# A change to a kernel

A Trainium2 kernel in raw Bass for eight cores. Each change is traced through the code before it is run; then its result is given, and at the end why.

## The inputs

From the reference program:

~~~python
kernel_name = 'mk_dlrm_tower_d1_rec_r8_507c0c'
~~~

The reference program's inputs, by name, type and shape, before any split over the cores:

~~~text
r_dense_x: float32 [2048, 128]
ids: int32 [2048, 26]
tbl_0: float32 [1000, 128]
tbl_1: float32 [1250, 128]
tbl_2: float32 [125000, 128]
tbl_3: float32 [1250, 128]
tbl_4: float32 [1000, 128]
tbl_5: float32 [1250, 128]
tbl_6: float32 [12500, 128]
tbl_7: float32 [1250, 128]
tbl_8: float32 [12500, 128]
tbl_9: float32 [12500, 128]
tbl_10: float32 [12500, 128]
tbl_11: float32 [12500, 128]
tbl_12: float32 [1000, 128]
tbl_13: float32 [1250, 128]
tbl_14: float32 [12500, 128]
tbl_15: float32 [1250, 128]
tbl_16: float32 [1250, 128]
tbl_17: float32 [1000, 128]
tbl_18: float32 [1000, 128]
tbl_19: float32 [12500, 128]
tbl_20: float32 [12500, 128]
tbl_21: float32 [1000, 128]
tbl_22: float32 [1250, 128]
tbl_23: float32 [1250, 128]
tbl_24: float32 [1250, 128]
tbl_25: float32 [1000, 128]
W_top1: float32 [479, 512]
b_top1: float32 [512]
W_top2: float32 [512, 256]
b_top2: float32 [256]
W_top3: float32 [256, 1]
~~~

## The kernel

This version passes the check below.

~~~python
from contextlib import ExitStack
import concourse.bass as bass
from concourse import mybir
F32 = mybir.dt.float32
F32R = mybir.dt.float32r
F16 = mybir.dt.float16
I32 = mybir.dt.int32
ALU = mybir.AluOpType
ACT = mybir.ActivationFunctionType
P = 128
NCORES = 8
NTILE = 2
BLK = NTILE * P
H1, H2 = 512, 256
NH1, NH2 = H1 // P, H2 // P
ROWS = (1000, 1250, 125000, 1250, 1000, 1250, 12500, 1250, 12500, 12500, 12500, 12500, 1000,
        1250, 12500, 1250, 1250, 1000, 1000, 12500, 12500, 1000, 1250, 1250, 1250, 1000)
NF = len(ROWS)
NHOT = 10
HOT = sorted(range(NF), key=lambda f: (ROWS[f], f))[:NHOT]
COLD = [f for f in range(NF) if f not in HOT]
NCOLD = len(COLD)
ORDER = [NF] + COLD + HOT
PITCH = 32
NCH = [-(-ROWS[f] // P) for f in HOT]
CH0 = [sum(NCH[:t]) for t in range(NHOT + 1)]
LOADS = [[0], [1], [2, 3, 4], [5, 6, 7], [8, 9]]
LOAD_OF = {t: n for n, ts in enumerate(LOADS) for t in ts}
PAIR = 2
NPAIR_HOT = NHOT // PAIR
assert NHOT % PAIR == 0
NSPLIT = 3
SPLIT_CH = max(NCH)
NPLACE = 2
PER_BANK = 4
NGROUP = NCOLD // PER_BANK
assert NCOLD % PER_BANK == 0
QUAD = 32
NQ = P // QUAD
SLOT = 64
PER_ZBANK = 512 // SLOT
NZBANK = QUAD // PER_ZBANK
NPART = 2
PART = QUAD // NPART
DOTS = NF
assert 2 * DOTS <= SLOT
NDIRECT = 4
FIRST_DIRECT = NF + 1 - NQ * NDIRECT
NREST = FIRST_DIRECT - 1
assert NREST * NREST <= P
REST, DENSE = NDIRECT, NDIRECT + 1
NSTEP = NDIRECT + 2
NPAIR = NF * (NF + 1) // 2
def direct_feature(j, k):
    return FIRST_DIRECT + NDIRECT * j + k
EARLY = [("O", 0), ("O", 1), ("T", 0, 0), ("O", 2), ("T", 0, 1), ("O", 3), ("T", 0, 2), ("O", 4), ("O", 5),
         ("T", 0, 3), ("O", 6), ("T", 1, 0), ("O", 7), ("T", 1, 1), ("O", 8), ("O", 9)]
LATE = [("T", 1, 2), ("T", 1, 3)]
FILLS = EARLY + LATE
NEARLY = len(EARLY)
FILL_OF = [FILLS.index(("O", t)) for t in range(NHOT)]
ONES_ROW, SIGN_ROW = NHOT, 32
SPREAD_ROWS = SIGN_ROW + NHOT
assert ONES_ROW < SIGN_ROW
def members(g):
    return range(PER_BANK * g, PER_BANK * (g + 1))
def pair_tables(j):
    return range(PAIR * j, PAIR * (j + 1))
def hot_runs(j):
    runs, at = [], 0
    for c in range(max(NCH[t] for t in pair_tables(j))):
        ts = [t for t in pair_tables(j) if c < NCH[t]]
        runs.append((c, ts, at))
        at += len(ts)
    return runs
def cols(s):
    return slice(P * s, P * (s + 1))
def laid_out(**widths):
    at, parts = 0, {}
    for name, width in widths.items():
        parts[name] = slice(at, at + width)
        at += width
    return parts, at
EARLY_PARTS, EARLY_WIDTH = laid_out(ident=P, dense_t=BLK)
WEIGHT_PARTS, WEIGHT_WIDTH = laid_out(w1=NSTEP * H1 - H1, w2=NH1 * H2, w3=NH2, b1=NH1, b2=NH2, w1_dense=H1)
SPREAD_PARTS, SPREAD_WIDTH = laid_out(ids=BLK + 2, weights=NHOT * P // 2)
def last_fill(s):
    return max(n for n, f in enumerate(FILLS) if f[0] == "O" or f[1] == s) + 1
def build(nc, d, cold_tables, out):
    with ExitStack() as ctx:
        def sb(name, shape, dt=F32):
            return ctx.enter_context(nc.sbuf_tensor(name, shape, dt))
        def psum(name):
            return ctx.enter_context(nc.psum_tensor(name, [P, 512], F32))
        def sem(name):
            return ctx.enter_context(nc.semaphore(name))
        ids_lim = sb("ids_lim", [P, NTILE + 2, NCOLD], I32)
        ids_neg = sb("ids_neg", [P, NTILE, NCOLD], I32)
        ids_ok = sb("ids_ok", [P, NTILE, NCOLD], I32)
        hot_load = sb("hot_load_sb", [SPREAD_ROWS, SPREAD_WIDTH], I32)
        hot_lim = hot_load[0:NHOT, SPREAD_PARTS["ids"]]
        spread = hot_load[:, SPREAD_PARTS["weights"]].bitcast(F16).rearrange("r (t p) -> r t p", p=P)
        hot_ids = sb("hot_ids", [SPREAD_ROWS, BLK], F16)
        behind = sb("behind", [P, NHOT, BLK], F16)
        emb = [sb(f"emb{s}", [P, NCOLD, P]) for s in range(NTILE)]
        embT = sb("embT", [P, BLK, PITCH])
        raw = sb("raw", [P, CH0[NHOT], P])
        tab_hi = [sb(f"tab_hi{k}", [P, SPLIT_CH, P], F32R) for k in range(NSPLIT)]
        tab_lo = [sb(f"tab_lo{k}", [P, SPLIT_CH, P], F32R) for k in range(NSPLIT)]
        hot = [sb(f"hot{k}", [P, BLK * max(sum(NCH[t] for t in pair_tables(j)) for j in range(k, NPAIR_HOT, NPLACE))],
                  F32R) for k in range(NPLACE)]
        rest = [emb[s][0:NREST, 0:NREST, :] for s in range(NTILE)]
        early_sb = sb("early_sb", [P, EARLY_WIDTH])
        ident_sb, dense_t = (early_sb[:, EARLY_PARTS[name]] for name in ("ident", "dense_t"))
        z = sb("z", [P, DENSE, BLK])
        weights_sb = sb("weights_sb", [P, WEIGHT_WIDTH])
        w1_sb, w2_sb, w3_sb, b1_sb, b2_sb, w1_dense = (weights_sb[:, WEIGHT_PARTS[name]] for name in
                                                       ("w1", "w2", "w3", "b1", "b2", "w1_dense"))
        w1_sb = w1_sb.rearrange("p (k h) -> p k h", h=H1)
        w2_sb = w2_sb.rearrange("p (m h) -> p m h", h=H2)
        h1 = sb("h1", [P, NH1, BLK])
        h2 = sb("h2", [P, NH2, BLK])
        y = sb("y", [1, BLK])
        tp = [psum(f"tp{k}") for k in range(2)]
        hp = [psum(f"hp{k}") for k in range(2)]
        dots = ctx.enter_context(nc.psum_tensor("dots", [P, QUAD, SLOT], F32))
        zp = [dots[:, PER_ZBANK * k:PER_ZBANK * (k + 1), :].rearrange("p i g -> p (i g)") for k in range(NZBANK)]
        spread_bank = zp + [hp[1]]
        assert NPAIR_HOT <= len(spread_bank)
        def fill_bank(n):
            return (tp + hp)[n % 4] if n < NEARLY else tp[n % 2]
        def layer_bank(s, m):
            return ((hp + tp)[m] if s == 0 else zp[m])[:, 0:P]
        def second_bank(s, n):
            return (hp, tp)[s][n][:, 0:P]
        def out_bank(s):
            return (hp, tp)[s][0][0:1, 0:P]
        def dot_slots(i0, n):
            return dots[:, i0:i0 + n, 0:2 * DOTS].rearrange("p i (e g) -> p i e g", g=DOTS)
        ids_in = sem("ids_in")
        hot_in = sem("hot_in")
        early_in = sem("early_in")
        weights_in = sem("weights_in")
        tables_in = [sem(f"tables_in{n}") for n in range(len(LOADS))]
        dense_put = sem("dense_put")
        pad_zero = sem("pad_zero")
        hot_cleared = sem("hot_cleared")
        clamped = sem("clamped")
        hot_clamped = sem("hot_clamped")
        ids_spread = sem("ids_spread")
        behind_ready = sem("behind_ready")
        table_hi = sem("table_hi")
        table_lo = sem("table_lo")
        hot_made = sem("hot_made")
        gathered = [[sem(f"gathered{s}_{g}") for g in range(NGROUP)] for s in range(NTILE)]
        filled = sem("filled")
        emptied = sem("emptied")
        interacted = [sem(f"interacted{s}") for s in range(NTILE)]
        dots_by_vector = [sem(f"dots_by_vector{s}") for s in range(NTILE)]
        dots_by_scalar = [sem(f"dots_by_scalar{s}") for s in range(NTILE)]
        rest_by_vector = [sem(f"rest_by_vector{s}") for s in range(NTILE)]
        rest_by_scalar = [sem(f"rest_by_scalar{s}") for s in range(NTILE)]
        rest_in = [sem(f"rest_in{s}") for s in range(NTILE)]
        h1_full = [sem(f"h1_full{s}") for s in range(NTILE)]
        h1_ready = [sem(f"h1_ready{s}") for s in range(NTILE)]
        h2_full = [sem(f"h2_full{s}") for s in range(NTILE)]
        h2_ready = [sem(f"h2_ready{s}") for s in range(NTILE)]
        y_full = [sem(f"y_full{s}") for s in range(NTILE)]
        y_ready = sem("y_ready")
        stored = sem("stored")
        def hot_chunk(t, c):
            j = t // PAIR
            at = next(at + ts.index(t) for chunk, ts, at in hot_runs(j) if chunk == c)
            return hot[j % NPLACE][:, BLK * at:BLK * (at + 1)]
        def raw_of(t):
            return raw[:, CH0[t]:CH0[t + 1], :]
        block = ctx.enter_context(nc.Block())
        @block.sync
        def _(sp):
            def load_tables(n):
                chunks = slice(CH0[LOADS[n][0]], CH0[LOADS[n][-1] + 1])
                sp.dma_start(raw[:, chunks, :], d["hot_tables"][:, chunks, :]).then_inc(tables_in[n], 16)
            sp.dma_start(ids_lim[:], d["ids_cold"]).then_inc(ids_in, 16)
            load_tables(0)
            load_tables(1)
            sp.dma_start(early_sb[:], d["early"]).then_inc(early_in, 16)
            for n in range(2, len(LOADS)):
                load_tables(n)
            sp.dma_start(weights_sb[:], d["weights"]).then_inc(weights_in, 16)
            for s in range(NTILE):
                sp.wait_ge(rest_by_vector[s], NPART)
                sp.wait_ge(rest_by_scalar[s], NPART)
                sp.dma_start(z[0:NREST * NREST, REST, cols(s)], rest[s]).then_inc(rest_in[s], 16)
            sp.wait_ge(y_ready, NTILE)
            sp.dma_start(out, y[:]).then_inc(stored, 16)
            sp.wait_ge(stored, 16)
        @block.gpsimd
        def _(pool):
            nc.gpsimd.memset(embT[:, :, NF + 1:PITCH], 0.0).then_inc(pad_zero, 1)
            pool.wait_ge(clamped, 3)
            for s in range(NTILE):
                for n in range(NCOLD):
                    nc.gpsimd.indirect_dma_start(
                        emb[s][:, n, :], None, cold_tables[n],
                        bass.IndirectOffsetOnAxis(ids_ok[:, s, n:n + 1], 0),
                    ).then_inc(gathered[s][n // PER_BANK], 16)
        def place(copy, s, part, quadrants, rest_done, direct_done):
            for c in quadrants:
                row = QUAD * c + PART * part
                last = copy(rest[s][:, :, row:row + PART],
                            dot_slots(PART * part, PART)[QUAD * c:QUAD * c + NREST, :, c % 2, 0:NREST
                                                         ].rearrange("a i b -> a b i"))
            last.then_inc(rest_done, 1)
            for c in quadrants:
                row = P * s + QUAD * c + PART * part
                for j in range(NQ):
                    b = direct_feature(j, 0) - 1
                    last = copy(z[QUAD * j:QUAD * (j + 1), 0:NDIRECT, row:row + PART],
                                dot_slots(PART * part, PART)[QUAD * c:QUAD * (c + 1), :, c % 2, b:b + NDIRECT
                                                             ].rearrange("a i b -> a b i"))
            last.then_inc(direct_done, 1)
        @block.scalar
        def _(act):
            act.dma_start(hot_load[:], d["hot_load"]).then_inc(hot_in, 16)
            def keep_behind(j):
                act.wait_ge(ids_spread, j + 1)
                nc.scalar.copy(behind[:, PAIR * j:PAIR * (j + 1), :],
                               spread_bank[j][:].rearrange("p (t b) -> p t b", b=BLK)).then_inc(behind_ready, 1)
            def make_high(t):
                act.wait_ge(tables_in[LOAD_OF[t]], 16)
                if t >= NSPLIT:
                    act.wait_ge(filled, FILL_OF[t - NSPLIT] + 1)
                nc.scalar.copy(tab_hi[t % NSPLIT][:, 0:NCH[t], :], raw_of(t)).then_inc(table_hi, 1)
            def empty(n):
                act.wait_ge(filled, n + 1)
                bank = fill_bank(n)
                if FILLS[n][0] == "O":
                    nc.scalar.copy(embT[:, :, 1 + NCOLD + FILLS[n][1]], bank[:, 0:BLK]).then_inc(emptied, 1)
                else:
                    _, s, g = FILLS[n]
                    m = members(g)
                    nc.scalar.copy(embT[:, cols(s), 1 + m[0]:2 + m[-1]].rearrange("d b f -> d f b"),
                                   bank[:, 0:P * len(m)].rearrange("d (f b) -> d f b", b=P)).then_inc(emptied, 1)
            def place_dots(s, part):
                act.wait_ge(interacted[s], part + 1)
                place(nc.scalar.copy, s, part, (2, 3), rest_by_scalar[s], dots_by_scalar[s])
            def relu_first(s, m):
                act.wait_ge(h1_full[s], m + 1)
                nc.scalar.activation(h1[:, m, cols(s)], layer_bank(s, m), ACT.Relu, bias=b1_sb[:, m:m + 1]
                                     ).then_inc(h1_ready[s], 1)
            def relu_second(s):
                for n in range(NH2):
                    act.wait_ge(h2_full[s], n + 1)
                    nc.scalar.activation(h2[:, n, cols(s)], second_bank(s, n), ACT.Relu, bias=b2_sb[:, n:n + 1]
                                         ).then_inc(h2_ready[s], 1)
            def output(s):
                act.wait_ge(y_full[s], 1)
                nc.scalar.copy(y[:, cols(s)], out_bank(s)).then_inc(y_ready, 1)
            for j in range(NPAIR_HOT):
                keep_behind(j)
            rounded = 0
            for n in range(NEARLY):
                while rounded < min(NHOT, NSPLIT) and FILL_OF[rounded] - 1 <= n:
                    make_high(rounded)
                    rounded += 1
                empty(n)
                if rounded >= NSPLIT and rounded < NHOT and n >= FILL_OF[rounded - NSPLIT]:
                    make_high(rounded)
                    rounded += 1
            for part in range(NPART):
                place_dots(0, part)
            for n in range(NEARLY, len(FILLS)):
                empty(n)
            for part in range(NPART):
                place_dots(1, part)
            act.wait_ge(weights_in, 16)
            for m in range(NH1):
                relu_first(0, m)
            for m in range(NH1):
                relu_first(1, m)
                if m == 1:
                    relu_second(0)
            output(0)
            relu_second(1)
            output(1)
        @block.vector
        def _(dve):
            nc.vector.memset(hot_ids[:], 1.0).then_inc(hot_cleared, 1)
            dve.wait_ge(ids_in, 16)
            ids_raw = ids_lim[:, 0:NTILE, :]
            rows, top = (ids_lim[:, NTILE + k:NTILE + k + 1, :].broadcast_to([P, NTILE, NCOLD]) for k in range(2))
            nc.vector.scalar_tensor_tensor(out=ids_neg[:], in0=ids_raw, scalar=0, in1=rows,
                                           op0=ALU.is_lt, op1=ALU.mult).then_inc(clamped, 1)
            dve.wait_ge(clamped, 1)
            nc.vector.tensor_tensor(ids_neg[:], ids_raw, ids_neg[:], ALU.add).then_inc(clamped, 1)
            dve.wait_ge(clamped, 2)
            nc.vector.scalar_tensor_tensor(out=ids_ok[:], in0=ids_neg[:], scalar=0, in1=top,
                                           op0=ALU.max, op1=ALU.min).then_inc(clamped, 1)
            dve.wait_ge(hot_in, 16)
            dve.wait_ge(hot_cleared, 1)
            hot_raw, hot_least, hot_top = hot_lim[:, 0:BLK], hot_lim[:, BLK:BLK + 1], hot_lim[:, BLK + 1:BLK + 2]
            nc.vector.tensor_scalar(hot_ids[0:NHOT, :], hot_raw, hot_least, hot_top, ALU.max, ALU.min)
            nc.vector.tensor_scalar(hot_ids[SIGN_ROW:SPREAD_ROWS, :], hot_raw, 0, None, ALU.is_lt
                                    ).then_inc(hot_clamped, 1)
            def make_hot(j):
                dve.wait_ge(behind_ready, j + 1)
                if j >= NPLACE:
                    dve.wait_ge(filled, FILL_OF[PAIR * (j - NPLACE) + PAIR - 1] + 1)
                for c, ts, at in hot_runs(j):
                    last = nc.vector.tensor_scalar(
                        hot[j % NPLACE][:, BLK * at:BLK * (at + len(ts))].rearrange("p (t b) -> p t b", b=BLK),
                        behind[:, ts[0]:ts[-1] + 1, :], float(c), None, ALU.is_equal)
                last.then_inc(hot_made, 1)
            def make_low(t):
                dve.wait_ge(table_hi, t + 1)
                if t >= NSPLIT:
                    dve.wait_ge(filled, FILL_OF[t - NSPLIT] + 1)
                half = NCH[t] // 2
                for c in (slice(0, half), slice(half, NCH[t])):
                    last = nc.vector.tensor_tensor(tab_lo[t % NSPLIT][:, c, :], raw_of(t)[:, c, :],
                                                   tab_hi[t % NSPLIT][:, c, :].bitcast(F32), ALU.subtract)
                last.then_inc(table_lo, 1)
            for j in range(NPAIR_HOT):
                make_hot(j)
                if j == 1:
                    dve.wait_ge(early_in, 16)
                    for s in range(NTILE):
                        nc.vector.tensor_copy(embT[:, cols(s), 0].rearrange("d (h i e) -> d h e i", h=2, e=2),
                                              dense_t[:, cols(s)].rearrange("d (h e i) -> d h e i", h=2, e=2)
                                              ).then_inc(dense_put, 1)
                for t in pair_tables(j):
                    make_low(t)
            for s in range(NTILE):
                for part in range(NPART):
                    dve.wait_ge(interacted[s], part + 1)
                    place(nc.vector.tensor_copy, s, part, (0, 1), rest_by_vector[s], dots_by_vector[s])
        @block.tensor
        def _(pe):
            pe.wait_ge(hot_in, 16)
            pe.wait_ge(hot_clamped, 1)
            for t in range(NHOT):
                j, k = divmod(t, PAIR)
                last = nc.tensor.matmul(spread_bank[j][:, BLK * k:BLK * (k + 1)], spread[:, t, :], hot_ids[:],
                                        start=True, stop=True)
                if k == PAIR - 1:
                    last.then_inc(ids_spread, 1)
            def fill(n):
                bank = fill_bank(n)
                if FILLS[n][0] == "O":
                    t = FILLS[n][1]
                    pe.wait_ge(hot_made, t // PAIR + 1)
                    pe.wait_ge(table_lo, t + 1)
                else:
                    _, s, g = FILLS[n]
                    pe.wait_ge(gathered[s][g], 16 * PER_BANK)
                before = [e for e in range(n) if fill_bank(e) is bank]
                if before:
                    pe.wait_ge(emptied, before[-1] + 1)
                if FILLS[n][0] == "O":
                    for c in range(NCH[t]):
                        nc.tensor.matmul(bank[:, 0:BLK], tab_hi[t % NSPLIT][:, c, :], hot_chunk(t, c),
                                         start=(c == 0), stop=False)
                        last = nc.tensor.matmul(bank[:, 0:BLK], tab_lo[t % NSPLIT][:, c, :], hot_chunk(t, c),
                                                start=False, stop=(c == NCH[t] - 1))
                else:
                    for k, m in enumerate(members(g)):
                        last = nc.tensor.transpose(bank[:, P * k:P * (k + 1)], emb[s][:, m, :], ident_sb)
                last.then_inc(filled, 1)
            def interact(s, part):
                if part == 0:
                    pe.wait_ge(emptied, last_fill(s))
                    pe.wait_ge(dense_put, s + 1)
                if s > 0:
                    pe.wait_ge(dots_by_vector[s - 1], part + 1)
                    pe.wait_ge(dots_by_scalar[s - 1], part + 1)
                for i in range(PART * part, PART * (part + 1)):
                    for h in range(2):
                        b = P * s + 2 * QUAD * h + 2 * i
                        last = nc.tensor.matmul(
                            dot_slots(i, 1)[2 * QUAD * h:2 * QUAD * (h + 1), 0, :, :],
                            embT[:, b:b + 2, :].rearrange("d e f -> d (e f)"), embT[:, b:b + 2, 1:NF + 1],
                            start=True, stop=True)
                last.then_inc(interacted[s], 1)
            def first_layer(s, m):
                columns = slice(P * m, P * (m + 1))
                nc.tensor.matmul(layer_bank(s, m), w1_dense[:, columns], dense_t[:, cols(s)], start=True, stop=False)
                for k in range(NDIRECT):
                    nc.tensor.matmul(layer_bank(s, m), w1_sb[:, k, columns], z[:, k, cols(s)],
                                     start=False, stop=False)
                pe.wait_ge(rest_in[s], 16)
                nc.tensor.matmul(layer_bank(s, m), w1_sb[0:NREST * NREST, REST, columns],
                                 z[0:NREST * NREST, REST, cols(s)], start=False, stop=True).then_inc(h1_full[s], 1)
            def second_layer(s):
                for n in range(NH2):
                    for m in range(NH1):
                        pe.wait_ge(h1_ready[s], m + 1)
                        last = nc.tensor.matmul(second_bank(s, n), w2_sb[:, m, P * n:P * (n + 1)], h1[:, m, cols(s)],
                                                start=(m == 0), stop=(m == NH1 - 1))
                    last.then_inc(h2_full[s], 1)
            def output(s):
                pe.wait_ge(h2_ready[s], NH2)
                for n in range(NH2):
                    last = nc.tensor.matmul(out_bank(s), w3_sb[:, n:n + 1], h2[:, n, cols(s)],
                                            start=(n == 0), stop=(n == NH2 - 1))
                last.then_inc(y_full[s], 1)
            pe.wait_ge(early_in, 16)
            for n in range(NEARLY):
                if n == 3:
                    pe.wait_ge(behind_ready, NPAIR_HOT)
                fill(n)
            pe.wait_ge(pad_zero, 1)
            for part in range(NPART):
                interact(0, part)
            for n in range(NEARLY, len(FILLS)):
                fill(n)
            for part in range(NPART):
                interact(1, part)
            pe.wait_ge(weights_in, 16)
            for m in range(NH1):
                first_layer(0, m)
            pe.wait_ge(dots_by_vector[1], NPART)
            pe.wait_ge(dots_by_scalar[1], NPART)
            first_layer(1, 0)
            first_layer(1, 1)
            second_layer(0)
            first_layer(1, 2)
            output(0)
            first_layer(1, 3)
            second_layer(1)
            output(1)
def pair_row(f, g):
    return f * (2 * NF + 1 - f) // 2 + g - f - 1
def kernel(**inputs):
    import numpy as np
    import concourse.bacc as bacc
    from concourse.bass_utils import run_bass_kernel_spmd
    ids = np.asarray(inputs["ids"])
    dense = np.asarray(inputs["r_dense_x"])
    batch = ids.shape[0]
    assert batch == NCORES * BLK
    w1 = np.asarray(inputs["W_top1"])
    w1_laid = np.zeros((DENSE, P, H1), w1.dtype)
    for j in range(NQ):
        for k in range(NDIRECT):
            b = direct_feature(j, k)
            for a in range(b):
                w1_laid[k, QUAD * j + a] = w1[pair_row(*sorted((ORDER[a], ORDER[b])))]
    for b in range(1, NREST + 1):
        for a in range(b):
            w1_laid[REST, NREST * a + b - 1] = w1[pair_row(*sorted((ORDER[a], ORDER[b])))]
    spread = np.zeros((SPREAD_ROWS, NHOT, P), np.float16)
    for t in range(NHOT):
        spread[t, t] = 1
        spread[ONES_ROW, t] = -NCH[t] * np.arange(P)
        spread[SIGN_ROW + t, t] = ROWS[HOT[t]]
    limit = np.broadcast_to(np.array([[ROWS[f] for f in COLD], [ROWS[f] - 1 for f in COLD]], np.int32), (P, 2, NCOLD))
    hot_limit = np.array([[-ROWS[f], ROWS[f] - 1] for f in HOT], np.int32)
    def whole(parts, width, **arrays):
        laid = np.zeros((P, width), np.float32)
        for name, part in parts.items():
            if name in arrays:
                laid[:, part] = arrays[name]
        return laid
    hot_tables = np.zeros((P, CH0[NHOT], P), np.float32)
    for t, f in enumerate(HOT):
        padded = np.zeros((P * NCH[t], P), np.float32)
        padded[:ROWS[f]] = inputs[f"tbl_{f}"]
        hot_tables[:, CH0[t]:CH0[t + 1]] = padded.reshape(P, NCH[t], P)
    same = {
        "hot_tables": hot_tables,
        "weights": whole(
            WEIGHT_PARTS, WEIGHT_WIDTH,
            w1=w1_laid.transpose(1, 0, 2).reshape(P, -1), w1_dense=w1[NPAIR:],
            w2=np.asarray(inputs["W_top2"]).reshape(NH1, P, H2).transpose(1, 0, 2).reshape(P, -1),
            w3=np.asarray(inputs["W_top3"]).reshape(NH2, P).T,
            b1=np.asarray(inputs["b_top1"]).reshape(NH1, P).T, b2=np.asarray(inputs["b_top2"]).reshape(NH2, P).T),
    }
    for f in COLD:
        same[f"tbl_{f}"] = np.ascontiguousarray(inputs[f"tbl_{f}"])
    in_maps = []
    for core in range(NCORES):
        mine = slice(BLK * core, BLK * (core + 1))
        cold = ids[mine][:, COLD].reshape(NTILE, P, NCOLD).transpose(1, 0, 2)
        hot_load = np.zeros((SPREAD_ROWS, SPREAD_WIDTH), np.int32)
        hot_load[0:NHOT, SPREAD_PARTS["ids"]] = np.concatenate([ids[mine][:, HOT].T, hot_limit], axis=1)
        hot_load[:, SPREAD_PARTS["weights"]] = spread.reshape(SPREAD_ROWS, -1).view(np.int32)
        dense_t = dense[mine].reshape(NTILE, 2, QUAD, 2, P).transpose(4, 0, 1, 3, 2).reshape(P, BLK)
        in_maps.append({
            "ids_cold": np.ascontiguousarray(np.concatenate([cold, limit], axis=1)),
            "hot_load": hot_load,
            "early": whole(EARLY_PARTS, EARLY_WIDTH, ident=np.eye(P), dense_t=dense_t),
            **same,
        })
    nc = bacc.Bacc("TRN2", target_bir_lowering=False, num_devices=NCORES)
    d = {name: nc.dram_tensor(name, a.shape, mybir.dt.from_np(a.dtype), kind="ExternalInput").ap()
         for name, a in in_maps[0].items()}
    out = nc.dram_tensor("out", (1, BLK), F32, kind="ExternalOutput").ap()
    build(nc, d, [d[f"tbl_{f}"] for f in COLD], out)
    r = run_bass_kernel_spmd(nc, in_maps, core_ids=list(range(NCORES)))
    outs = [r.results[core]["out"].reshape(NTILE, 2, 2, QUAD).transpose(0, 1, 3, 2) for core in range(NCORES)]
    return np.concatenate([o.reshape(BLK, 1) for o in outs], axis=0)
~~~

## The check

Each version is built for the chip and then run in the instruction-level simulator with its race detector on. The run must end, and the outputs must be finite and agree with the reference within bounds. A version can fail by a data race, a semaphore race, a deadlock, NaN or inf, wrong values, a read of memory that it has not written, or a refusal by the build. The simulator fills memory that was never written with NaN and refuses most reads of bytes that still belong to an earlier tile. The race detector takes semaphore waits and drains, with what follows from them, as order. Queue order serves between TensorE's matmuls and transposes, except in the row-tile case below; on another engine it does not order a compute instruction's write after an earlier compute instruction's read, whatever the distance. It also counts as data races, when nothing orders them, two engines on one PSUM bank and 32-partition quadrant, reads included; two matmuls from different row tiles of one tiling mode into one bank and quadrant; and two Pool instructions in which different Q7 cores both read or both write the same 16 partitions, the cores being counted from each operand's start partition. A wait on an engine's compute instruction covers its earlier compute instructions. Most reads of SBUF or PSUM bytes last written under another tensor's name are refused, padding included.

## Change 1, to the kernel above

~~~diff
--- before.py
+++ after.py
@@ -30,6 +30,8 @@
 NPAIR_HOT = NHOT // PAIR
 assert NHOT % PAIR == 0
 NSPLIT = 3
+LOW_BY_POOL = {5: 8, 9: 16}
+LOW_BY_VECTOR = [t for t in range(NHOT) if t not in LOW_BY_POOL]
 SPLIT_CH = max(NCH)
 NPLACE = 2
 PER_BANK = 4
@@ -53,6 +55,8 @@
 NPAIR = NF * (NF + 1) // 2
 def direct_feature(j, k):
     return FIRST_DIRECT + NDIRECT * j + k
+PADS_OF_TILE = 4
+PAD_BEHIND = [{1: 0, 3: 1, 5: 2, 7: 3}, {26: 0, 27: 1, 28: 2, 29: 3}]
 EARLY = [("O", 0), ("O", 1), ("T", 0, 0), ("O", 2), ("T", 0, 1), ("O", 3), ("T", 0, 2), ("O", 4), ("O", 5),
          ("T", 0, 3), ("O", 6), ("T", 1, 0), ("O", 7), ("T", 1, 1), ("O", 8), ("O", 9)]
 LATE = [("T", 1, 2), ("T", 1, 3)]
@@ -130,11 +134,11 @@
         def fill_bank(n):
             return (tp + hp)[n % 4] if n < NEARLY else tp[n % 2]
         def layer_bank(s, m):
-            return ((hp + tp)[m] if s == 0 else zp[m])[:, 0:P]
+            return (hp[m % 2] if s == 0 else zp[m])[:, 0:P]
         def second_bank(s, n):
-            return (hp, tp)[s][n][:, 0:P]
+            return (tp, hp)[s][n][:, 0:P]
         def out_bank(s):
-            return (hp, tp)[s][0][0:1, 0:P]
+            return (tp, hp)[s][0][0:1, 0:P]
         def dot_slots(i0, n):
             return dots[:, i0:i0 + n, 0:2 * DOTS].rearrange("p i (e g) -> p i e g", g=DOTS)
         ids_in = sem("ids_in")
@@ -151,6 +155,7 @@
         behind_ready = sem("behind_ready")
         table_hi = sem("table_hi")
         table_lo = sem("table_lo")
+        low_by_pool = {t: sem(f"low_by_pool{t}") for t in LOW_BY_POOL}
         hot_made = sem("hot_made")
         gathered = [[sem(f"gathered{s}_{g}") for g in range(NGROUP)] for s in range(NTILE)]
         filled = sem("filled")
@@ -196,7 +201,20 @@
             sp.wait_ge(stored, 16)
         @block.gpsimd
         def _(pool):
-            nc.gpsimd.memset(embT[:, :, NF + 1:PITCH], 0.0).then_inc(pad_zero, 1)
+            def behind_gather(i):
+                for s in range(NTILE):
+                    if i in PAD_BEHIND[s]:
+                        size = P // PADS_OF_TILE
+                        b = P * s + size * PAD_BEHIND[s][i]
+                        nc.gpsimd.memset(embT[:, b:b + size, NF + 1:PITCH], 0.0).then_inc(pad_zero, 1)
+                for t, first in LOW_BY_POOL.items():
+                    c = i - first
+                    if 0 <= c < NCH[t]:
+                        if c == 0:
+                            pool.wait_ge(table_hi, t + 1)
+                        nc.gpsimd.tensor_tensor(
+                            tab_lo[t % NSPLIT][:, c, :], raw_of(t)[:, c, :],
+                            tab_hi[t % NSPLIT][:, c, :].bitcast(F32), ALU.subtract).then_inc(low_by_pool[t], 1)
             pool.wait_ge(clamped, 3)
             for s in range(NTILE):
                 for n in range(NCOLD):
@@ -204,6 +222,7 @@
                         emb[s][:, n, :], None, cold_tables[n],
                         bass.IndirectOffsetOnAxis(ids_ok[:, s, n:n + 1], 0),
                     ).then_inc(gathered[s][n // PER_BANK], 16)
+                    behind_gather(s * NCOLD + n)
         def place(copy, s, part, quadrants, rest_done, direct_done):
             for c in quadrants:
                 row = QUAD * c + PART * part
@@ -269,18 +288,20 @@
                     rounded += 1
             for part in range(NPART):
                 place_dots(0, part)
-            for n in range(NEARLY, len(FILLS)):
-                empty(n)
+            empty(NEARLY)
+            act.wait_ge(weights_in, 16)
+            relu_first(0, 0)
+            relu_first(0, 1)
+            empty(NEARLY + 1)
+            relu_first(0, 2)
+            relu_first(0, 3)
             for part in range(NPART):
                 place_dots(1, part)
-            act.wait_ge(weights_in, 16)
-            for m in range(NH1):
-                relu_first(0, m)
-            for m in range(NH1):
+            relu_second(0)
+            relu_first(1, 0)
+            output(0)
+            for m in range(1, NH1):
                 relu_first(1, m)
-                if m == 1:
-                    relu_second(0)
-            output(0)
             relu_second(1)
             output(1)
         @block.vector
@@ -329,7 +350,8 @@
                                               dense_t[:, cols(s)].rearrange("d (h e i) -> d h e i", h=2, e=2)
                                               ).then_inc(dense_put, 1)
                 for t in pair_tables(j):
-                    make_low(t)
+                    if t not in LOW_BY_POOL:
+                        make_low(t)
             for s in range(NTILE):
                 for part in range(NPART):
                     dve.wait_ge(interacted[s], part + 1)
@@ -349,7 +371,10 @@
                 if FILLS[n][0] == "O":
                     t = FILLS[n][1]
                     pe.wait_ge(hot_made, t // PAIR + 1)
-                    pe.wait_ge(table_lo, t + 1)
+                    if t in LOW_BY_POOL:
+                        pe.wait_ge(low_by_pool[t], NCH[t])
+                    else:
+                        pe.wait_ge(table_lo, LOW_BY_VECTOR.index(t) + 1)
                 else:
                     _, s, g = FILLS[n]
                     pe.wait_ge(gathered[s][g], 16 * PER_BANK)
@@ -370,6 +395,7 @@
                 if part == 0:
                     pe.wait_ge(emptied, last_fill(s))
                     pe.wait_ge(dense_put, s + 1)
+                    pe.wait_ge(pad_zero, PADS_OF_TILE * (s + 1))
                 if s > 0:
                     pe.wait_ge(dots_by_vector[s - 1], part + 1)
                     pe.wait_ge(dots_by_scalar[s - 1], part + 1)
@@ -383,6 +409,8 @@
                 last.then_inc(interacted[s], 1)
             def first_layer(s, m):
                 columns = slice(P * m, P * (m + 1))
+                if s == 0 and m >= 2:
+                    pe.wait_ge(h1_ready[0], m - 1)
                 nc.tensor.matmul(layer_bank(s, m), w1_dense[:, columns], dense_t[:, cols(s)], start=True, stop=False)
                 for k in range(NDIRECT):
                     nc.tensor.matmul(layer_bank(s, m), w1_sb[:, k, columns], z[:, k, cols(s)],
@@ -408,24 +436,26 @@
                 if n == 3:
                     pe.wait_ge(behind_ready, NPAIR_HOT)
                 fill(n)
-            pe.wait_ge(pad_zero, 1)
             for part in range(NPART):
                 interact(0, part)
-            for n in range(NEARLY, len(FILLS)):
-                fill(n)
+            fill(NEARLY)
+            pe.wait_ge(weights_in, 16)
+            pe.wait_ge(dots_by_vector[0], NPART)
+            pe.wait_ge(dots_by_scalar[0], NPART)
+            first_layer(0, 0)
+            first_layer(0, 1)
+            fill(NEARLY + 1)
+            first_layer(0, 2)
+            first_layer(0, 3)
             for part in range(NPART):
                 interact(1, part)
-            pe.wait_ge(weights_in, 16)
-            for m in range(NH1):
-                first_layer(0, m)
+            second_layer(0)
             pe.wait_ge(dots_by_vector[1], NPART)
             pe.wait_ge(dots_by_scalar[1], NPART)
             first_layer(1, 0)
-            first_layer(1, 1)
-            second_layer(0)
-            first_layer(1, 2)
             output(0)
-            first_layer(1, 3)
+            for m in range(1, NH1):
+                first_layer(1, m)
             second_layer(1)
             output(1)
 def pair_row(f, g):
~~~

### Trace

1. The diff, in order.
- New constants `LOW_BY_POOL`, `LOW_BY_VECTOR`, `PADS_OF_TILE`, `PAD_BEHIND`.
- `layer_bank(0, m)` becomes `hp[m % 2]`; `second_bank` and `out_bank` swap `hp` and `tp`.
- Two semaphores, `low_by_pool5` and `low_by_pool9`.
- Pool: the single pad memset becomes eight; 18 subtracts into `tab_lo` are added, all placed between gathers.
- ScalarE: the first two relus of tile 0 move between `empty(16)` and `empty(17)`, the other two right after `empty(17)`; `relu_second(0)` and `output(0)` move.
- VectorE: `make_low` is skipped for t = 5 and 9.
- TensorE: new waits for the low parts, a `pad_zero` wait in `interact`, an `h1_ready[0]` wait in `first_layer`, and a new tail order.

2. Numbers. The seven tables of 1000 rows come first, then three of 1250, so NCH = 8 seven times and then 10 three times. NCOLD = 16, giving 32 gathers. FILL_OF = [0,1,3,5,7,8,10,12,14,15]. Fills 2,4,6,9 are tile 0 transposes; 11,13,16,17 are tile 1.

3. Do the Pool trips cover every chunk? For t=5, c = i-8, so i=8..15 gives c=0..7, which is 8 increments against a wait of `NCH[5]` = 8. For t=9, i=16..25 gives c=0..9, 10 against 10. Each semaphore is waited only at its total, and only Pool increments it. The last trip, i=31, does nothing extra.

4. Is `tab_lo[2]` free when Pool writes t=5? Pool waits `table_hi` >= 6. ScalarE's `make_high(5)` first waits `filled` >= FILL_OF[2]+1 = 4, so fill 3, the reader of table 2's halves, is complete. VectorE's write of table 2 precedes fill 3 through `table_lo`. For t=9 the slot is 0, last used by table 6; `make_high(9)` waits `filled` >= 11, past fill 10. Both are ordered transitively. The `raw` bytes are covered too, since `make_high` waits `tables_in[LOAD_OF[t]]` before its increment.

5. Can a later writer overtake Pool's reads or writes? Table 8 reuses slot 2. `make_high(8)` and `make_low(8)` both wait `filled` >= 9; fill 8 waits `low_by_pool[5]` >= 8. Hence all eight Pool subtracts precede the overwrite. Slot 0 has no user after table 9.

6. `table_lo` now counts eight increments. LOW_BY_VECTOR = [0,1,2,3,4,6,7,8]; table 4 waits 5, table 6 waits 6, table 8 waits 8. VectorE increments in that order, and `make_low` keeps its `table_hi` wait of t+1, right because ScalarE still makes all ten highs.

7. Can Pool's waits block a gather that feeds them? `make_high(5)` follows `empty(4)`. Fill 4 needs gathers 4..7, and Pool stops only after issuing gather 8. `make_high(9)` follows `empty(10)`. Fills up to 10 need gathers 0..15, and fill 8 needs the subtracts through i=15; Pool stops for t=9 only after gather 16. VectorE's `make_hot(4)` waits `filled` >= 9, reached with the same work. Fill 11 needs gathers 16..19, released once fill 10 is done and `make_high(9)` has run. No cycle appears.

8. Is the operand legal on Pool? All three are SBUF, [128,128] slices with unit step, fp32 in and F32R out, the same subtract that VectorE performed. The Trainium skill, in its GPSIMD reference, says ordinary elementwise work there computes in fp32, and PSUM is not touched. It does not mention F32R outputs, so a small doubt stays. Different Q7 cores on one partition group: every operand starts at partition 0, so core k always serves its own 16, and chunks are disjoint. No subtract reads what a previous Pool instruction wrote.

9. Pads. Tile 0: i=1,3,5,7 write columns b=0,32,64,96, each 32 wide. Tile 1: i=26..29 write 128,160,192,224. The range 27..31 of the last axis is covered, and no copy into `embT` reaches past index 26. `interact(0,0)` waits 4, `interact(1,0)` waits 8; the first interacts read b<128 only. Could other increments meet the 4? The Pool sequence issues tile 1 pads after the first four and after its `table_hi` waits, which stand behind completed gathers; one in-order engine supplies all. The removed lone `pe.wait_ge(pad_zero, 1)` is therefore replaced.

10. Bank walk on TensorE. Early fills use tp0, tp1, hp0, hp1 in rotation. `interact(0,0)` waits `emptied` >= `last_fill(0)` = 16, since fill 15 is an "O". So hp0 and hp1 are free when `first_layer(0,0)` and `(0,1)` write them. Fill 16 goes to tp0 after `emptied` 13, fill 17 to tp1 after 14.

11. Reuse of hp: `first_layer(0,2)` waits `h1_ready[0]` >= 1, which is relu (0,0) leaving hp0; `(0,3)` waits 2, leaving hp1. While ScalarE reads hp0, TensorE writes hp1 or tp1, a different bank.

12. Inputs of the moved first layer: `z[:, k, cols(0)]` comes from both placers. TensorE waits `dots_by_vector[0]` and `dots_by_scalar[0]` at 2 before it. The rest row has `rest_in[0]` >= 16. `weights_in` stands ahead on both engines. SP issues the weights load with no wait before it, so nothing circular arises.

13. `second_layer(0)` writes tp0 and tp1. `interact(1,0)` already waited `emptied` >= 18, so fills 16 and 17 are drained. It waits `h1_ready[0]` up to 4. `output(0)` writes tp0 row 0 after `h2_ready[0]` >= 2, hence after both reads of tp. `second_layer(1)` uses hp0 and hp1, whose last readers were relus (0,2) and (0,3), covered by the same `h1_ready[0]` = 4. `output(1)` follows `h2_ready[1]` >= 2. `first_layer(1, m)` uses zp[m] after all dots of tile 1 are placed.

14. Engine orders against each other. ScalarE: empty 16, relu 00, 01, empty 17, relu 02, 03, place 1, second 0, relu 10, output 0, relu 11..13, second 1, output 1. TensorE: fill 16, layer 00, 01, fill 17, 02, 03, interact 1, second 0, layer 10, output 0, 11..13, second 1, output 1. Each ScalarE wait on TensorE names an item that stands no later in its list, and TensorE's back waits (among them `h1_ready` 1 and 2, `emptied` 18, dots of tile 1, `h2_ready[0]`) name earlier ScalarE items. No deadlock.

15. Reuse of `emb` as `rest`: tile 1 placement waits `interacted[1]`, after fills 16 and 17 read `emb[1]`. Tile 0 likewise follows its transposes.

16. Weighing: no fault found. The riskiest new access is Pool's write into `tab_lo[2]` and `tab_lo[0]`, with no `filled` wait of its own; `pool.wait_ge(table_hi, t + 1)` closes it through `make_high`'s wait. The remaining doubt is the F32R output on Pool. A pass is the forecast.

Verdict before the run: it passes the check (chance of passing: 90 in 100).

### Result

The version passed the check. It also gave the right result on a Trainium2 chip.

## Why change 1 passed

A near version failed with a data race:

~~~text
PsumBankConflict: PSUM bank conflict (core 0): PE WRITE(hp0) and the earlier Activation READ(hp0) both use PSUM bank 2, partitions 0-31, and nothing orders them: the earlier instruction is Activation instruction #57 and engine PE is only synchronized with Activation instructions through #56.
Prior Instruction I-300 : ACT Activation wait:S[h1_full0]>=3 out=[dt.float32@h1_set+512:[[1024, 128], [1, 128]]] in=[dt.float32@hp0_set:[[512, 128], [1, 128]], dt.float32@weights_sb_set+3588:[[4104, 128], [1, 1]], 1, 0] func=ActivationFunctionType.Relu  update:S[h1_ready0]++1
[cut]
~~~

From that version to this one:

~~~diff
--- before.py
+++ after.py
@@ -137,7 +137,7 @@
             return (hp[m % 2] if s == 0 else zp[m])[:, 0:P]
         def second_bank(s, n):
-            return (hp, tp)[s][n][:, 0:P]
+            return (tp, hp)[s][n][:, 0:P]
         def out_bank(s):
-            return (hp, tp)[s][0][0:1, 0:P]
+            return (tp, hp)[s][0][0:1, 0:P]
         def dot_slots(i0, n):
             return dots[:, i0:i0 + n, 0:2 * DOTS].rearrange("p i (e g) -> p i e g", g=DOTS)
~~~

The easiest place to break is the new tail, where `second_layer(0)` starts writing PSUM while ScalarE may still run `relu_first(0, 2)`. Its first matmul waits only `h1_ready[0]` >= 1, although `layer_bank` now puts m = 2 of tile 0 in `hp[0]`.

The line that keeps it right is `return (tp, hp)[s][n][:, 0:P]`, which sends tile 0 to `tp`. The last readers there are `empty(16)` and `empty(17)`, and `interact(1, 0)` has already waited `emptied` >= 18. Tile 1 takes `hp`, and `second_layer(0)` has waited `h1_ready[0]` up to 4 before that.

The near version had `(hp, tp)`. Its message names I-300, a Relu waiting `h1_full0` >= 3 and reading `hp0_set` into `h1_set+512`: this is `relu_first(0, 2)`. TensorE knew Activation only through #56, likely `empty(17)`, which stands just before it. The PE write is likely the first matmul of `second_layer(0)`.

The deciding rule, stated by the message and the PSUM page, is that two engines may not use one bank and quadrant unordered, reads included.

The Pool subtracts are ordered by `pool.wait_ge(table_hi, t + 1)` behind the `filled` wait in `make_high`, and fills 8 and 15 wait for all 8 and 10 increments.

The trace in hindsight. The forecast was right. Step 13 decided it: it closes `tp` with `emptied` >= 18 and `hp` with `h1_ready[0]` = 4.

Step 11 is false in "While ScalarE reads hp0, TensorE writes hp1 or tp1". During `relu_first(0, 2)` TensorE may also write the dots banks, through `interact(1, part)`, and `tp0`, because `second_layer(0)` opens on `h1_ready[0]` >= 1. These are still other banks, so its conclusion stands.

Step 16 ranked the Pool write into `tab_lo` riskiest; the near run shows the bank choice was at least as exposed. Step 8 left F32R output on Pool open; the build, the simulator and the chip result settle it for this subtract.

To carry over. When layers are reordered and PSUM banks reassigned between two engines, check the first write of each accumulation group against the last reader of its bank, using only the waits passed before that first matmul and not those later in the group.
